# A change to a kernel

A Trainium2 kernel in raw Bass. Each change is traced through the code before it is run; then its result is given, and at the end why.

## The inputs

From the reference program:

~~~python
kernel_name = 'mk_adaln_d1_jaxref_r8_dee7d3'
~~~

The reference program's inputs, by name, type and shape:

~~~text
L0_attn_hidden_states: float32 [16, 256, 256]
L0_attn_wq_a: float32 [192, 256]
L0_attn_q_norm_w: float32 [192]
L0_attn_wq_b: float32 [3072, 192]
L0_attn_wkv_a: float32 [128, 256]
L0_attn_kv_norm_w: float32 [64]
L0_attn_wkv_b: float32 [4096, 64]
L0_attn_wo: float32 [256, 2048]
L0_ffn_router_weight: float32 [256]
L0_ffn_router_bias: float32 [1]
L0_ffn_w1: float32 [256, 1024]
L0_ffn_b1: float32 [1024]
L0_ffn_w2: float32 [1024, 256]
L0_ffn_b2: float32 [256]
L0_c: float32 [16, 256]
L0_wmod: float32 [256, 1536]
~~~

## The kernel

This version passes the check below. Parts that the changes do not touch are left out, as marked.

~~~python
from contextlib import ExitStack
import numpy as np
import concourse.bass as bass
from concourse import mybir
F32 = mybir.dt.float32
F32R = mybir.dt.float32r
ACT = mybir.ActivationFunctionType
ALU = mybir.AluOpType
P = 128
B, S, D = 16, 256, 256
NH, QL, KL, DR, DN, DV = 16, 192, 64, 64, 128, 128
DFF = 1024
NT = S // P
KD = D // P
NP = NH // 2
NG = NP // 4
# ... lines 17 to 19 left out
NF = DFF // P
# ... lines 21 to 28 left out
def adaln_layer(nc, x, q_norm_w, router_w, router_b, w1, b1, w2, b2, wmod, c_cols, wa_cols, wqn_rows, wqp_cols, wkv_rows,
                wo_cols, kw_both, ident_in, mask_in, rope_rows, rope_tokens, out):
    mod_rows = nc.dram_tensor("mod_rows", (B, 4 * D), F32, kind="Internal").ap()
    with ExitStack() as ctx:
# ... lines 33 to 36 left out
        banks = ctx.enter_context(nc.psum_tensor("bank", [P, 8, 512], F32))
        bank = [banks[:, i, :] for i in range(8)]
        x_sb = sb("x_sb", [P, B * NT * D])
        ident = sb("ident", [P, P])
# ... lines 41 to 56 left out
        act_hi = sb("act_hi", [P, NF * S], F32R, t_ctx)
        act_lo = sb("act_lo", [P, NF * S], F32R, t_ctx)
# ... lines 59 to 62 left out
        act_full = sb("act_full", [P, NF * S])
# ... lines 64 to 82 left out
        mod_g = sb("mod_g", [P, 2, D])
        h2 = sb("h2", [P, 2, NT * D])
        h2_n = sb("h2_n", [P, NT * D])
# ... lines 86 to 155 left out
        f_sum = sb("f_sum", [P, NT * D])
        f_mix = sb("f_mix", [P, NT * D])
        f_gate = sb("f_gate", [P, NT * D])
        f_out = sb("f_out", [P, 2, NT * D])
        f_wg = sb("f_wg", [P, NT * D])
        f_bw = sb("f_bw", [P, NT * D])
        f_rest = sb("f_rest", [P, NT * D])
# ... lines 163 to 212 left out
        a_qgen = sem("a_qgen")
        a_rot = sem("a_rot")
        a_latq = sem("a_latq")
# ... lines 216 to 231 left out
        ld_ffn = [sem("ld_w1"), sem("ld_w2")]
        ld_ffn_small = sem("ld_ffn_small")
        ld_modh = [sem("ld_modh_even"), sem("ld_modh_odd")]
        ld_modg = [sem("ld_modg_even"), sem("ld_modg_odd")]
# ... lines 236 to 242 left out
        f_h2 = sem("f_h2")
        f_rout = sem("f_rout")
        f_tanh = sem("f_tanh")
        f_summed = sem("f_summed")
        f_ht = sem("f_ht")
# ... lines 248 to 250 left out
        f_act = sem("f_act")
        f_lo = sem("f_lo")
        f_down = sem("f_down")
        f_mixed = sem("f_mixed")
        f_half = sem("f_half")
        f_own = sem("f_own")
        f_weight = sem("f_weight")
        f_bias = sem("f_bias")
        f_scaled_last = sem("f_scaled_last")
        f_gated = sem("f_gated")
        f_done = sem("f_done")
# ... lines 262 to 279 left out
        def last_batches(b, n):
            return isinstance(b, int) and b + n >= B
        block = ctx.enter_context(nc.Block())
        @block.sync
        def _(sp):
# ... lines 285 to 292 left out
            sp.dma_start(ident[:, :], ident_in).then_inc(ld_ident, 16)
# ... lines 294 to 318 left out
            def load_g(b, slot):
                sp.dma_start(mod_g[:, slot, :], mod_rows[bass.ds(b, 1), 3 * D:4 * D].broadcast_to([P, D])).then_inc(ld_modg[slot], 16)
# ... lines 321 to 329 left out
            sp.dma_start(w1_nat.rearrange("p (k n) -> p k n", k=KD), w1.rearrange("(k p) n -> p k n", p=P)).then_inc(ld_ffn[0], 16)
            sp.dma_start(w2_nat.rearrange("p (k n) -> p k n", k=NF), w2.rearrange("(k p) n -> p k n", p=P)).then_inc(ld_ffn[1], 16)
            def next_h(b, slot):
                sp.wait_ge(f_h2, b + 1)
                load_h(b + 2, slot)
            def next_g(b, slot):
                sp.wait_ge(f_gated, b + 1)
                load_g(b + 2, slot)
            def store(b, slot):
                sp.wait_ge(f_done, b + 1)
# ... lines 340 to 352 left out
            for t in range(NT):
                sp.wait_ge(f_done, B + t)
# ... lines 355 to 358 left out
        def _(pe):
# ... lines 360 to 374 left out
            def turn_x(n):
# ... lines 376 to 380 left out
                for k in range(KD):
                    for t in range(NT):
                        last = nc.tensor.transpose(bank[0][:, k * S + t * P:k * S + t * P + P],
                                                   xhat[:, n % 2, t * D + k * P:t * D + k * P + P], ident[:, :])
                last.then_inc(p_ht, 1)
            def project_x(n, t):
# ... lines 387 to 391 left out
                for k in range(KD):
                    c0 = k * S + t * P
                    last = mm(bank[2 + 2 * (n % 2) + t][:, 0:WA], h_t[:, n % 2, c0:c0 + P], wa_t[:, k * WA:k * WA + WA],
                              start=(k == 0), stop=(k == KD - 1))
                last.then_inc(p_proj, 1)
            def turn_q(n):
# ... lines 398 to 403 left out
                for t in range(NT):
                    nc.tensor.transpose(to[:, t * P:t * P + P], qn[:, n % 2, t * P:t * P + P], ident[:, :])
                nc.tensor.transpose(to[:, S:S + P], qn[:, n % 2, S:NT * QL], ident[:, :]).then_inc(p_tq, 1)
            def turn_k(n):
# ... lines 408 to 410 left out
                for t in range(NT):
                    last = nc.tensor.transpose(bank[6][:, t * P:t * P + P], keys[:, n % 2, t, :], ident[:, :])
# ... lines 413 to 444 left out
            def modulation(n):
# ... lines 446 to 450 left out
                for k in range(KD):
                    last = mm(bank[7][0:B, :], silu_t[:, k * B:k * B + B], wmod_late[:, k, n * 512:n * 512 + 512],
                              start=(k == 0), stop=(k == KD - 1))
                last.then_inc(s_mod, 1)
            def queries(b, p):
                if p == 0:
                    pe.wait_ge(q_hi_done, 2 * (b + 1))
                if later(b, 1) or p >= 1:
                    pe.wait_ge(a_latq, NP * b + p)
                else:
                    pe.wait_ge(p_hsb, B)
                w = [slice(p * 256 + tile * P, p * 256 + tile * P + P) for tile in range(2)]
# ... lines 463 to 472 left out
                last.then_inc(a_qgen, 1)
            def scores(b, p, first=False):
# ... lines 475 to 478 left out
                for j in range(2):
                    if not first:
# ... lines 481 to 486 left out
            def turn_probs(b, p):
                u = NP * b + p
                pe.wait_ge(a_norm, u + 1)
                for j in range(2):
                    if later(b, 1) or p >= 1:
                        pe.wait_ge(a_pt[j], u)
                    for n in range(3):
                        last = nc.tensor.transpose(bank[3 + j][:, n * P:n * P + P], probs[:, p % 2, j, n * P:n * P + P], ident[:, :])
                    last.then_inc(a_ptr, 1)
            def weigh(b, g):
                n2 = NG * b + g
# ... lines 498 to 511 left out
            def project(b, g, half, pairs):
                n2 = NG * b + g
                pe.wait_ge(a_olo, 2 * n2 + half + 1)
                if g == 0 and half == 0:
                    if later(b, 1):
                        pe.wait_ge(a_gated, b)
                    else:
                        pe.wait_ge(p_kq, B)
                for i in pairs:
                    w = slice((4 * g + 2 * half + i) * D, (4 * g + 2 * half + i) * D + D)
                    for t in range(NT):
                        last = three(bank[7][:, t * D:t * D + D], (o_hi[:, i * S + t * P:i * S + t * P + P], o_lo[:, i * S + t * P:i * S + t * P + P]),
                                     (wout_hi[:, w], wout_lo[:, w]), g == 0 and half == 0 and i == 0 and t == 0,
                                     g == NG - 1 and half == 1 and i == 1, skip_group_check=True)
                if 1 in pairs:
                    last.then_inc(a_out, 1)
            def before(b, p, lag):
# ... lines 529 to 534 stand in the diff
                    if first and p == 0:
                        turn_q(B - 1)
                        turn_k(B - 1)
                    if not first or p >= 2:
                        turn_probs(*before(b, p, 2))
                    if p + 2 < NP:
                        queries(b, p + 2)
                    elif not last:
# ... lines 543 to 548 stand in the diff
                        project(*group(b, p, 7), 1, (0,))
                    if p % 4 == 0 and not first:
                        project(*group(b, p, 8), 1, (1,))
            def turn_h(b, slot):
# ... lines 553 to 559 stand in the diff
                for j in range(2):
                    f = 2 * g + j
                    for k in range(KD):
                        w = slice(k * DFF + f * P, k * DFF + f * P + P)
                        last = three(bank[g][:, j * S:j * S + S], (w1_hi[:, w], w1_lo[:, w]),
                                     (h2_hi[:, k * S:k * S + S], h2_lo[:, k * S:k * S + S]), k == 0, k == KD - 1)
# ... lines 566 to 591 left out
                    turn_k(b - 1)
            turn_q(B - 2)
            turn_k(B - 2)
            attention(0, first=True)
# ... lines 596 to 604 stand in the diff
            weigh(B - 1, NG - 1)
            up_first(2)
            project(B - 1, NG - 1, 0, (0, 1))
            up_first(3)
            project(B - 1, NG - 1, 1, (0, 1))
            leave(pe, "tensor")
            def down(b, slot, first=False):
                if not first:
                    pe.wait_ge(f_summed, b)
                for g in range(NF // 2):
                    if first:
                        pe.wait_ge(f_w, NF // 2 + g + 1)
                    pe.wait_ge(f_lo, (NF // 2) * b + g + 1)
                    for f in (2 * g, 2 * g + 1):
                        for t in range(NT):
                            a = slice(f * S + t * P, f * S + t * P + P)
                            done = three(bank[4 + t][:, 0:D], (act_hi[:, a], act_lo[:, a]),
                                         (w2_hi[:, f * D:f * D + D], w2_lo[:, f * D:f * D + D]), f == 0, f == NF - 1)
                    if g == 1:
                        turn_h(b + 1, 1 - slot)
                done.then_inc(f_down, 1)
            def up(b):
                pe.wait_ge(f_hsplit, b + 1)
                for g in range(NF // 2):
                    pe.wait_ge(f_act, (b - 1) * (NF // 2) + g + 1)
                    up_part(b, g)
            def down_last():
                b = B - 1
                pe.wait_ge(f_summed, b)
# ... lines 634 to 640 stand in the diff
                    done.then_inc(f_half, 1)
            down(0, 0, first=True)
            with pe.Fori(0, (B - 2) // 2) as i:
                for slot in range(2):
# ... lines 645 to 649 left out
        def _(dve):
# ... lines 651 to 666 left out
            v.tensor_tensor(silu_t[:, :], c_t[:, :], sig_t[:, :], ALU.mult).then_inc(silu_done, 1)
            def statistics(i, part=0, parts=1):
# ... lines 669 to 671 left out
                for n in range(n0 + part * size, n0 + part * size + size):
                    last = v.bn_stats(bn_raw[:, n, :], x_sb[:, n * D:n * D + D])
# ... lines 674 to 676 left out
            def moments(i):
                c = slice(*GROUPS[i])
                even, odd = bn_raw[:, c, 0:3], bn_raw[:, c, 3:6]
                v.tensor_tensor(tok_mean[:, c], even[:, :, 1], odd[:, :, 1], ALU.add)
                v.tensor_tensor(tok_gap[:, c], even[:, :, 1], odd[:, :, 1], ALU.subtract)
                link(v.tensor_tensor(tok_m2[:, c], even[:, :, 2], odd[:, :, 2], ALU.add))
                link(v.scalar_tensor_tensor(out=tok_gap2[:, c], in0=tok_gap[:, c], scalar=0.25, in1=tok_gap[:, c],
                                            op0=ALU.mult, op1=ALU.mult))
                link(v.scalar_tensor_tensor(out=tok_shift[:, c], in0=tok_m2[:, c], scalar=1.0 / D, in1=tok_gap2[:, c],
                                            op0=ALU.mult, op1=ALU.add))
                v.tensor_scalar_add(tok_var[:, c], tok_shift[:, c], LN_EPS).then_inc(var_done, 1)
            def shift(i):
                c = slice(*GROUPS[i])
                dve.wait_ge(rstd_done, i + 1)
                link(v.scalar_tensor_tensor(out=tok_shift[:, c], in0=tok_mean[:, c], scalar=-0.5, in1=tok_rstd[:, c],
                                            op0=ALU.mult, op1=ALU.mult))
            def normed(n):
                if n >= 2:
                    dve.wait_ge(p_ht, n - 1)
                for t in range(NT):
                    g = n * NT + t
                    last = v.tensor_scalar(xhat[:, n % 2, t * D:t * D + D], x_sb[:, g * D:g * D + D],
                                           tok_rstd[:, g:g + 1], tok_shift[:, g:g + 1], ALU.mult, ALU.add)
                last.then_inc(p_xhat, 1)
            def rows(n):
# ... lines 702 to 710 left out
                for c0, n0, n1 in ((0, 0, P), (S, P, QL)):
                    v.tensor_tensor(qn[:, s, c0:c0 + NT * (n1 - n0)].rearrange("p (t c) -> p t c", t=NT), src[:, :, n0:n1],
                                    r[:, :, 0:1].broadcast_to([P, NT, n1 - n0]), ALU.mult)
                v.tensor_tensor(keys[:, s, :, 0:KL], src[:, :, QL:QL + KL], r[:, :, 1:2].broadcast_to([P, NT, KL]), ALU.mult)
                v.tensor_tensor(kr_cos[:, s, :, :], src[:, :, r0:r2], rope_tok[:, :, 0:DR], ALU.mult)
                v.tensor_tensor(kr_sin[:, s, :, 0:DR // 2], src[:, :, r1:r2], rope_tok[:, :, DR:DR + DR // 2], ALU.mult)
                v.tensor_tensor(kr_sin[:, s, :, DR // 2:DR], src[:, :, r0:r1], rope_tok[:, :, DR + DR // 2:2 * DR],
                                ALU.mult).then_inc(p_rows, 1)
# ... lines 719 to 723 left out
            def absorb(b):
                kind, m = fold(b)
                src = bank[7]
                if kind == 0:
                    dve.wait_ge(s_wq_hi, m + 1)
                    v.scalar_tensor_tensor(out=lat_part(wq_lo0[:, :], m), in0=src[:, 0:S].rearrange("p (n c) -> p n c", n=2), scalar=qw[:, 0:1],
                                           in1=lat_part(wq_hi0[:, :].bitcast(F32), m), op0=ALU.mult, op1=ALU.subtract)
                    v.scalar_tensor_tensor(out=lat_part(wq_hl1[KW1:P, :], m), in0=src[0:KW1, S:2 * S].rearrange("p (n c) -> p n c", n=2),
                                           scalar=qw[0:KW1, 1:2], in1=lat_part(wq_hl1[0:KW1, :].bitcast(F32), m),
                                           op0=ALU.mult, op1=ALU.subtract).then_inc(s_wq_lo, 1)
                if kind == 1:
                    dve.wait_ge(s_wout_hi, m + 1)
                    w = slice(2 * m * D, 2 * m * D + 2 * D)
                    v.scalar_tensor_tensor(out=wout_lo[:, w], in0=src[:, :], scalar=kw_col[:, 0:1], in1=wout_hi[:, w].bitcast(F32),
                                           op0=ALU.mult, op1=ALU.subtract).then_inc(s_wout_free, 1)
            def pe_low(i):
# ... lines 740 to 743 left out
                v.scalar_tensor_tensor(out=pe_part(lo, g), in0=nat[:, g * NP // 2:(g + 1) * NP // 2, :], scalar=w,
                                       in1=pe_part(hi.bitcast(F32), g), op0=ALU.mult, op1=ALU.subtract).then_inc(pe_lo_done, 1)
# ... lines 746 to 748 left out
            def split_q(b, part):
                dve.wait_ge(q_hi_done, 2 * b + part + 1)
                if part == 0:
                    last = v.tensor_tensor(q_lo0[:, :], qn_t0[:, bass.ds(b * S, S)], q_hi0[:, :].bitcast(F32), ALU.subtract)
                else:
                    for t in range(NT):
                        row, col = slice(t * KW1, t * KW1 + KW1), slice(t * P, t * P + P)
                        last = v.tensor_tensor(q_lo1[0:KW1, col], qn_t1[row, bass.ds(b * P, P)], q_hi1[row, col].bitcast(F32), ALU.subtract)
                last.then_inc(q_split, 1)
            def masked(b, p):
                u = NP * b + p
                if not isinstance(b, int) or u >= 2:
                    dve.wait_ge(a_exp, 2 * (u - 1))
                for j in range(2):
# ... lines 763 to 765 left out
                    v.tensor_tensor_reduce(out=o[:, 0:P], in0=s[:, 0:P], in1=mask_pad[:, P:2 * P], scale=-SCALE, scalar=3.0e38,
                                           op0=ALU.add, op1=ALU.min, accum_out=m[:, 2 * j:2 * j + 1])
                    v.tensor_tensor_reduce(out=o[:, P:SCORE], in0=s[:, P:SCORE], in1=mask_pad[:, :], scale=-SCALE, scalar=3.0e38,
                                           op0=ALU.add, op1=ALU.min, accum_out=m[:, 2 * j + 1:2 * j + 2]).then_inc(a_masked, 1)
            def rotate(b, p):
                u = NP * b + p
                dve.wait_ge(a_qgen, u + 1)
                if not isinstance(b, int) or u >= 2:
                    dve.wait_ge(a_query, u - 1)
                src = bank[0][:, S:2 * S]
                v.tensor_tensor(pe_cos[:, p % 2, :], src, rope[:, 0:S], ALU.mult)
                v.stream_shuffle(pe_rot[:, p % 2, :], src, SWAP16).then_inc(a_rot, 1)
            def keep_pt(b, p):
                u = NP * b + p
                dve.wait_ge(a_ptr, 2 * u + 1)
                if not isinstance(b, int) or u >= 4:
                    dve.wait_ge(a_pv, NG * b + p // 4)
                v.tensor_copy(pt[:, p % 4, 0, :], bank[3][:, 0:SCORE]).then_inc(a_pt[0], 1)
            def invert(b, p):
                u = NP * b + p
                dve.wait_ge(a_exp, 2 * (u + 1))
                if not isinstance(b, int) or u >= 2:
                    dve.wait_ge(a_norm, u - 1)
                v.reciprocal(row_inv[:, p % 2, :], row_sum[:, p % 2, :]).then_inc(a_inv, 1)
            def split_o(b, g, half):
                dve.wait_ge(a_ohi, 2 * (NG * b + g) + half + 1)
                v.tensor_tensor(o_lo[:, :], bank[5 + half][:, :], o_hi[:, :].bitcast(F32), ALU.subtract).then_inc(a_olo, 1)
            def gate(b, t):
                if t == 0:
                    dve.wait_ge(a_out, 2 * NG * (b + 1))
                    dve.wait_ge(gate_loaded, 16 * (b + 1))
                    dve.wait_ge(gated_free, b + 1)
                last = v.tensor_tensor(gated[:, t * D:t * D + D], bank[7][:, t * D:t * D + D], gate_a[:, :], ALU.mult)
                if t == NT - 1:
                    last.then_inc(a_gated, 1)
            def before(b, p, lag):
                return (b, p - lag) if p >= lag else (b - 1, p - lag + NP)
            def group(b, p, lag):
# ... lines 804 to 817 stand in the diff
                    if p + 2 < NP:
                        rotate(b, p + 2)
                    elif not last:
                        rotate(b + 1, p + 2 - NP)
                    if last and p == 0:
                        variance(0)
                    if last and p == 2:
# ... lines 825 to 834 stand in the diff
                        split_q(b + 1, 0)
                        split_q(b + 1, 1)
            def chain(b, n, ins):
                ins.then_inc(vec_step, 1)
                dve.wait_ge(vec_step, 2 * b + base + n)
            def variance(b):
                if isinstance(b, int) and b == B - 1:
                    dve.wait_ge(gated_free, B + 1)
                for t in range(NT):
                    last = v.bn_stats(f_bn[:, t, :], x_sb[:, bass.ds((b * NT + t) * D, D)])
# ... lines 845 to 850 left out
            def normed2(b, first=False):
                dve.wait_ge(f_rstd_done, b + 1)
                v.scalar_tensor_tensor(out=f_shift[:, :], in0=f_stat[:, :, 0], scalar=-1.0, in1=f_rstd[:, :],
                                       op0=ALU.mult, op1=ALU.mult).then_inc(f_shifted, 1)
                if not first:
                    dve.wait_ge(f_scaled, b)
                dve.wait_ge(f_shifted, b + 1)
                for t in range(NT):
                    last = v.tensor_scalar(h2_n[:, t * D:t * D + D], x_sb[:, bass.ds((b * NT + t) * D, D)],
                                           f_rstd[:, t:t + 1], f_shift[:, t:t + 1], ALU.mult, ALU.add)
                last.then_inc(f_xhat, 1)
            def low_w(n):
                dve.wait_ge(f_hi_w, n + 1)
                g = n % (NF // 2)
                if n < NF // 2:
                    v.tensor_tensor(w1_part(w1_lo[:, :], g), w1_part(w1_nat, g), w1_part(w1_hi[:, :].bitcast(F32), g),
                                    ALU.subtract).then_inc(f_w, 1)
                else:
                    v.tensor_tensor(w2_part(w2_lo[:, :], g), w2_part(w2_nat, g), w2_part(w2_hi[:, :].bitcast(F32), g),
                                    ALU.subtract).then_inc(f_w, 1)
# ... lines 871 to 876 stand in the diff
                v.tensor_tensor(act_lo[:, a], act_full[:, a], act_hi[:, a].bitcast(F32), ALU.subtract).then_inc(f_lo, 1)
            statistics(0)
            shift(0)
            normed(0)
# ... lines 881 to 921 left out
                rows(b)
            keep_k(B - 2)
            base = step[0]
            attention(0, first=True)
# ... lines 926 to 937 stand in the diff
                split_o(B - 1, NG - 1, half)
            leave(dve, "vector")
            def score(b, slot):
                dve.wait_ge(f_h2, b + 1)
                if not isinstance(b, int) or b >= 2:
                    dve.wait_ge(f_tanh, b - 1)
                carry_wait()
                for t in range(NT):
                    last = v.tensor_tensor_reduce(out=rout_junk[:, t, :], in0=h2[:, slot, t * D:t * D + D], in1=rw_row[:, :],
                                                  scale=1.0, scalar=0.0, op0=ALU.mult, op1=ALU.add,
                                                  accum_out=rout[:, slot, t:t + 1])
                last.then_inc(f_rout, 1)
            def mix(b, slot):
                dve.wait_ge(f_down, b + 1)
                if not isinstance(b, int) or b >= 1:
                    dve.wait_ge(f_gated, b)
                for t in range(NT):
                    v.tensor_tensor(f_sum[:, t * D:t * D + D], bank[4 + t][:, 0:D], b2_row[:, :], ALU.add)
                dve.wait_ge(f_tanh, b + 1)
                last = v.tensor_scalar(rout_w[:, slot, :], rout_t[:, slot, :], 1.0, 0.5, ALU.add, ALU.mult)
                last.then_inc(f_summed, 1)
                dve.wait_ge(f_summed, b + 1)
                for t in range(NT):
                    last = v.scalar_tensor_tensor(out=f_mix[:, t * D:t * D + D], in0=f_sum[:, t * D:t * D + D],
                                                  scalar=rout_w[:, slot, t:t + 1], in1=h2[:, slot, t * D:t * D + D],
                                                  op0=ALU.mult, op1=ALU.add)
                last.then_inc(f_mixed, 1)
            def finish_last():
                dve.wait_ge(f_tanh, B)
                v.tensor_scalar(rout_w[:, 1, :], rout_t[:, 1, :], 1.0, 0.5, ALU.add, ALU.mult).then_inc(f_summed, 1)
                dve.wait_ge(f_summed, B)
                dve.wait_ge(ld_modg[1], 16 * (B // 2))
                for t in range(NT):
                    last = v.tensor_scalar(f_wg[:, t * D:t * D + D], mod_g[:, 1, :], rout_w[:, 1, t:t + 1], None, ALU.mult)
                last.then_inc(f_weight, 1)
                dve.wait_ge(f_weight, 1)
                wide = b2_row[:, :].rearrange("p (a d) -> p a d", a=1).broadcast_to([P, NT, D])
# ... lines 975 to 982 stand in the diff
                    col = slice(t * D, t * D + D)
                    dve.wait_ge(f_half, t + 1)
                    v.tensor_tensor(f_mix[:, col], bank[4 + t][:, 0:D], f_wg[:, col], ALU.mult).then_inc(f_scaled_last, 1)
                    dve.wait_ge(f_scaled_last, t + 1)
                    v.tensor_tensor(f_out[:, 1, col], f_mix[:, col], f_rest[:, col], ALU.add).then_inc(f_done, 1)
            def products(b):
                split_act(b, 0)
                if not last_batches(b, 2):
# ... lines 991 to 997 stand in the diff
                    normed2(b + 2)
# ... lines 999 to 1004 stand in the diff
            products(0)
            for t in range(NT):
                gate(B - 1, t)
            enter(dve, "vector", 1)
            dve.wait_ge(ld_ffn_small, 16 * 4)
# ... lines 1010 to 1016 stand in the diff
                feed(2 * i + 1, 1)
            feed(B - 4, 0)
            feed(B - 3, 1)
# ... lines 1020 to 1023 left out
        def _(act):
# ... lines 1025 to 1027 left out
            act.dma_start(x_sb[:, n0 * D:n1 * D].rearrange("p (n d) -> p n d", d=D),
# ... lines 1029 to 1037 left out
            def modulated(n):
# ... lines 1039 to 1043 left out
                for k in range(KD):
# ... lines 1045 to 1081 left out
            def round_q(b, part):
                src = bass.ds(b * S, S)
                if isinstance(b, int) and b == 0:
                    act.wait_ge(p_kq, 1)
                if part == 0:
                    if not isinstance(b, int) or b >= 1:
                        act.wait_ge(a_qgen, NP * b)
# ... lines 1089 to 1094 left out
            def swap_key(b, half):
                if half == 0 and (not isinstance(b, int) or b >= 2):
                    act.wait_ge(a_score, 2 * NP * (b - 1))
                if isinstance(b, int) and b == 0:
                    act.wait_ge(p_kk, 1)
                own, other = slice(half * 64, half * 64 + 64), slice(64 - half * 64, P - half * 64)
                a(key_sw[own, bass.ds((b % 2) * S, S)], key_t[other, bass.ds(b * S, S)], ACT.Copy).then_inc(k_swapped, 1)
            def latent_rows(b, p):
                u = NP * b + p
                act.wait_ge(a_rot, u + 1)
                if not isinstance(b, int) or u >= 2:
# ... lines 1106 to 1108 left out
                a(query[64:128, p % 2, S:2 * S], src[64:128, 0:S], ACT.Copy).then_inc(a_latq, 1)
            def exps(b, p, j):
                u = NP * b + p
                if j == 0 and (not isinstance(b, int) or u >= 2):
# ... lines 1113 to 1115 left out
                for t, c in enumerate((slice(0, P), slice(P, SCORE))):
# ... lines 1117 to 1120 left out
            def keep_pt(b, p):
                u = NP * b + p
                act.wait_ge(a_ptr, 2 * u + 2)
                if not isinstance(b, int) or u >= 4:
                    act.wait_ge(a_pv, NG * b + p // 4)
                a(pt[:, p % 4, 1, :], bank[4][:, 0:SCORE], ACT.Copy).then_inc(a_pt[1], 1)
            def keep_latent(b):
                if not isinstance(b, int) or b >= 1:
                    act.wait_ge(a_pv, NG * b)
# ... lines 1130 to 1133 left out
            def round_o(b, g, half):
                n2 = NG * b + g
                act.wait_ge(a_pv, n2 + 1)
                if not isinstance(b, int) or n2 >= 1 or half:
                    act.wait_ge(a_out, 2 * n2 + half)
                a(o_hi[:, :], bank[5 + half][:, :], ACT.Copy).then_inc(a_ohi, 1)
            def before(b, p, lag):
                return (b, p - lag) if p >= lag else (b - 1, p - lag + NP)
            def group(b, p, lag):
                return (b, (p - lag) // 4) if p >= lag else (b - 1, (p - lag + NP) // 4)
            def attention(b, first=False, last=False):
                for p in range(NP):
                    if p + 1 < NP:
# ... lines 1147 to 1156 stand in the diff
                        keep_q(B - 1)
                    exps(b, p, 0)
                    if p in (0, 4) and not last:
                        swap_key(b + 1, p // 4)
                    if p == 5 and not last:
# ... lines 1162 to 1172 stand in the diff
                    act.wait_ge(f_up, (NF // 2) * b)
                a(h2_hi[:, :], bank[0 if first else 6][:, :], ACT.Copy).then_inc(f_hhi, 1)
            def high_w(n):
                g = n % (NF // 2)
                if n < NF // 2:
                    a(w1_part(w1_hi[:, :], g), w1_part(w1_nat, g), ACT.Copy).then_inc(f_hi_w, 1)
                else:
                    a(w2_part(w2_hi[:, :], g), w2_part(w2_nat, g), ACT.Copy).then_inc(f_hi_w, 1)
# ... lines 1181 to 1200 left out
                    swap_key(0, b - 7)
            keep_q(B - 2)
            keep_latent(0)
            attention(0, first=True)
# ... lines 1205 to 1212 stand in the diff
                high_w(4 + n)
            round_o(B - 1, NG - 1, 0)
            a(warm[:, :], half_neg[:, 0:1], ACT.Gelu_apprx_tanh)
            round_o(B - 1, NG - 1, 1)
            leave(act, "scalar")
            def gelus(b, first=False):
                if first:
                    act.wait_ge(f_w, NF // 2)
                else:
                    act.wait_ge(f_down, b)
                for g in range(NF // 2):
# ... lines 1224 to 1229 stand in the diff
            def router(b, slot):
                act.wait_ge(f_rout, b + 1)
                if not isinstance(b, int) or b >= 2:
                    act.wait_ge(f_mixed, b - 1)
                a(rout_t[:, slot, :], rout[:, slot, :], ACT.Tanh, bias=rb_col[:, 1:2], scale=0.5).then_inc(f_tanh, 1)
            gelus(0, True)
# ... lines 1236 to 1243 stand in the diff
                    router(2 * i + 2 + slot, slot)
            gelus(B - 1)
        @block.gpsimd
        def _(pool):
# ... lines 1248 to 1256 left out
            def token_rstd(i):
                c = slice(*GROUPS[i])
                pool.wait_ge(var_done, i + 1)
                g.tensor_tensor(tok_rstd[:, c], tok_var[:, c], half_neg[:, c], ALU.pow).then_inc(rstd_done, 1)
            def scale_kv(n):
# ... lines 1262 to 1265 left out
                g.tensor_tensor(part, part, kw_row[:, :].rearrange("p (a c) -> p a c", a=1).broadcast_to([P, 4, KL]),
                                ALU.mult).then_inc(kv_scaled, 1)
            def rms(n):
                s = n % 2
                pool.wait_ge(p_sq, 2 * n + 2)
                link(g.tensor_tensor(rms_var[:, s, :], sumsq[:, s, :], rms_eps[:, :], ALU.add))
# ... lines 1272 to 1274 left out
            def finish_keys(n):
# ... lines 1276 to 1278 left out
                for t in range(NT):
# ... lines 1280 to 1282 left out
                    last = g.tensor_tensor(dst, runs(kr_cos[:, s, t, :]), runs(kr_sin[:, s, t, :]), ALU.add)
                last.then_inc(p_norm, 1)
            def limited_gates(part):
# ... lines 1286 to 1295 left out
                if part == 2:
                    link(g.tensor_tensor(up, up, side, ALU.mult))
                if part == 3:
                    link(g.tensor_scalar(side, raw[:, 0::3, :], 0.0, None, ALU.is_lt))
                if part == 4:
                    link(g.tensor_tensor(down, down, side, ALU.mult))
                if part == 5:
                    link(g.tensor_tensor(lim[:, 0::3, :], up, down, ALU.add))
                if part == 6:
                    g.tensor_scalar(lim[:, 1, :], raw[:, 2, :], 1.0, None, ALU.add)
                    g.tensor_copy(lim[:, 2, :], raw[:, 1, :]).then_inc(mod_out_done, 1)
            base_u = B + 1 + 7
            def finish_rope(b, p):
                u = NP * b + p
                pool.wait_ge(a_rot, u + 1)
                g.tensor_tensor(pe_rot[:, p % 2, :], pe_rot[:, p % 2, :], rope[:, S:2 * S], ALU.mult).then_inc(pool_step, 1)
                done = 2 * u + base_u - (1 if isinstance(b, int) and u == 0 else 0)
                pool.wait_ge(pool_step, done + 1)
                pool.wait_ge(a_latq, u + 1)
                g.tensor_tensor(query[0:64, p % 2, S:2 * S], pe_rot[0:64, p % 2, :], pe_cos[0:64, p % 2, :], ALU.add).then_inc(pool_step, 1)
                pool.wait_ge(pool_step, done + 2)
                g.tensor_tensor(query[64:128, p % 2, 0:S], pe_rot[64:128, p % 2, :], pe_cos[64:128, p % 2, :], ALU.add).then_inc(a_query, 1)
                pool.wait_ge(a_query, u + 1)
            def normalise(b, p):
# ... lines 1320 to 1322 left out
                for t, (c0, n) in enumerate(((0, P), (P, S))):
                    part = probs[:, p % 2, :, c0:c0 + n]
                    last = g.tensor_tensor(part, part, inv[:, :, t:t + 1].broadcast_to([P, 2, n]), ALU.mult)
                last.then_inc(a_norm, 1)
            def rstd(b):
                pool.wait_ge(f_var_done, b + 1)
                g.tensor_tensor(f_rstd[:, :], f_var[:, :], half_neg[:, 0:NT], ALU.pow).then_inc(f_rstd_done, 1)
            def scale_rows(b, slot, nth):
                pool.wait_ge(ld_modh[slot], 16 * nth)
                pool.wait_ge(f_xhat, b + 1)
                for t in range(NT):
                    last = g.tensor_tensor(h2_m[:, t * D:t * D + D], h2_n[:, t * D:t * D + D], mod_h[:, slot, 0:D], ALU.mult)
                last.then_inc(f_scaled, 1)
            def shift_rows(b, slot):
                pool.wait_ge(f_scaled, b + 1)
                if not isinstance(b, int) or b >= 2:
                    pool.wait_ge(f_mixed, b - 1)
                for t in range(NT):
                    last = g.tensor_tensor(h2[:, slot, t * D:t * D + D], h2_m[:, t * D:t * D + D], mod_h[:, slot, D:2 * D], ALU.add)
                last.then_inc(f_h2, 1)
                pool.wait_ge(f_h2, b + 1)
            def add_out(b):
                pool.wait_ge(a_gated, b + 1)
                rows = x_sb[:, bass.ds(b * NT * D, NT * D)]
                g.tensor_tensor(rows, rows, gated[:, :], ALU.add).then_inc(gated_free, 1)
                pool.wait_ge(gated_free, b + 2)
            def attention(b, first=False, last=False):
                for p in range(NP):
                    if p + 1 < NP:
                        finish_rope(b, p + 1)
                    elif not last:
# ... lines 1354 to 1360 stand in the diff
                    if last and p == 2:
# ... lines 1362 to 1369 stand in the diff
            rms(0)
            for b in range(B):
                if b == B - 2:
                    pool.wait_ge(ld_rope, 32)
# ... lines 1374 to 1385 left out
                if b in (4, 5, 6, 8, 9, 10, 11):
                    limited_gates((4, 5, 6, 8, 9, 10, 11).index(b))
            attention(0, first=True)
            with pool.Fori(1, B - 1) as b:
# ... lines 1390 to 1395 stand in the diff
                pool.wait_ge(ld_modg[slot], 16 * (before + 1))
                if not isinstance(before, int) or before:
                    pool.wait_ge(stored[slot], 16 * before)
                for t in range(NT):
                    last = g.tensor_tensor(f_gate[:, t * D:t * D + D], f_mix[:, t * D:t * D + D], mod_g[:, slot, :], ALU.mult)
                last.then_inc(f_gated, 1)
                pool.wait_ge(f_gated, b + 1)
                g.tensor_tensor(f_out[:, slot, :], f_gate[:, :], x_sb[:, bass.ds(b * NT * D, NT * D)], ALU.add).then_inc(f_done, 1)
                pool.wait_ge(f_done, b + 1)
            def ahead(b, slot, nth):
                rstd(b)
                scale_rows(b, slot, nth)
            def two_steps(i):
# ... lines 1409 to 1413 left out
                if not isinstance(i, int) or i < B // 2 - 2:
# ... lines 1415 to 1417 left out
            ahead(2, 0, 2)
            add_out(B - 1)
            enter(pool, "gpsimd", 1)
            two_steps(0)
# ... lines 1422 to 1436 stand in the diff
    rows = [DN + half * 32 + g * 16 + j for half, g in RUNS for j in range(16)]
    heads = wq_b.reshape(NH, DN + DR, QL)
    return {"c_cols": c.reshape(B, KD, P).transpose(2, 1, 0).reshape(P, KD * B),
            "wa_cols": np.concatenate([wq_a, wkv_a]).reshape(WA, KD, P).transpose(2, 1, 0).reshape(P, KD * WA),
# ... lines 1441 to 1445 left out
def shape_constants():
# ... lines 1447 to 1455 left out
    return {"ident": np.eye(P, dtype=f), "mask": masks, "rope_rows": rows.astype(f), "rope_tokens": tokens.astype(f)}
def kernel(**inputs):
# ... lines 1458 to 1462 left out
    given["L0_ffn_b1"] = given["L0_ffn_b1"].reshape(NF, P).T
# ... lines 1464 to 1472 left out
~~~

## The check

Each version is built for the chip and then run in the instruction-level simulator with its race detector on. The run must end, and the outputs must be finite and agree with the reference within bounds. A version can fail by a data race, a semaphore race, a deadlock, NaN or inf, wrong values, a read of memory that it has not written, or a refusal by the build. The simulator fills memory that was never written with NaN and refuses most reads of bytes that still belong to an earlier tile.

## Change 1, to the kernel above

~~~diff
--- before.py
+++ after.py
@@ -529,6 +529,14 @@
                 return (b, p - lag) if p >= lag else (b - 1, p - lag + NP)
             def group(b, p, lag):
                 return (b, (p - lag) // 4) if p >= lag else (b - 1, (p - lag + NP) // 4)
+            def turn_first():
+                pe.wait_ge(f_h2, 1)
+                pe.wait_ge(a_latq, NP * B)
+                for k in range(KD):
+                    for t in range(NT):
+                        last = nc.tensor.transpose(bank[0][:, k * S + t * P:k * S + t * P + P],
+                                                   h2[:, 0, t * D + k * P:t * D + k * P + P], ident[:, :])
+                last.then_inc(f_ht, 1)
             def attention(b, first=False, last=False):
                 for p in range(NP):
                     scores(b, p, first and p == 0)
@@ -543,6 +551,8 @@
                         queries(b + 1, p + 2 - NP)
                     if p % 4 == 1 and (not first or p >= 5):
                         weigh(*group(b, p, 5))
+                    if last and p == 6:
+                        turn_first()
                     if p % 4 == 2 and (not first or p >= 6):
                         project(*group(b, p, 6), 0, (0, 1))
                     if p % 4 == 3 and (not first or p >= 7):
@@ -553,7 +563,7 @@
                 pe.wait_ge(f_h2, b + 1)
                 for k in range(KD):
                     for t in range(NT):
-                        last = nc.tensor.transpose(bank[0 if isinstance(b, int) and b == 0 else 6][:, k * S + t * P:k * S + t * P + P],
+                        last = nc.tensor.transpose(bank[6][:, k * S + t * P:k * S + t * P + P],
                                                    h2[:, slot, t * D + k * P:t * D + k * P + P], ident[:, :])
                 last.then_inc(f_ht, 1)
             def up_part(b, g):
@@ -596,9 +606,8 @@
             with pe.Fori(1, B - 1) as b:
                 attention(b)
             attention(B - 1, last=True)
-            turn_h(0, 0)
+            project(B - 1, NG - 2, 1, (1,))
             turn_probs(B - 1, NP - 2)
-            project(B - 1, NG - 2, 1, (1,))
             up_first(0)
             turn_probs(B - 1, NP - 1)
             up_first(1)
@@ -634,7 +643,7 @@
                 for t in range(NT):
                     for f in range(NF):
                         if t == 0:
-                            pe.wait_ge(f_lo, (NF // 2) * b + f // 2 + 1)
+                            pe.wait_ge(f_lo, (NF // 2) * b + f // 2 + 1 + (1 if f == NF - 1 else 0))
                         a = slice(f * S + t * P, f * S + t * P + P)
                         done = three(bank[4 + t][:, 0:D], (act_hi[:, a], act_lo[:, a]),
                                      (w2_hi[:, f * D:f * D + D], w2_lo[:, f * D:f * D + D]), f == 0, f == NF - 1)
@@ -804,14 +813,18 @@
                 return (b, (p - lag) // 4) if p >= lag else (b - 1, (p - lag + NP) // 4)
             def attention(b, first=False, last=False):
                 for p in range(NP):
+                    if last and p >= NP - 2:
+                        invert(b, p - 1)
+                        split_o(b, 0, p - NP + 2)
                     masked(b, p)
                     if first and p == 0:
                         keep_k(B - 1)
                     if not first or p >= 1:
-                        invert(*before(b, p, 1))
+                        if not last or p < NP - 2:
+                            invert(*before(b, p, 1))
                     if p == 5 and not first:
                         gate(b - 1, 1)
-                    if p % 4 in (2, 3) and (not first or p >= 6):
+                    if p % 4 in (2, 3) and (not first or p >= 6) and (not last or p < NP - 2):
                         split_o(*group(b, p, 4 + p % 4), p % 4 - 2)
                     if not first or p >= 2:
                         keep_pt(*before(b, p, 2))
@@ -825,10 +838,10 @@
                         normed2(0, True)
                     if last and p == 5:
                         variance(1)
+                    if last and p == NP - 2:
+                        low_w(0)
                     if last and p == NP - 1:
-                        normed2(1)
-                        low_w(0)
-                        low_w(1)
+                        split_h(0)
                     if p == 4 and not first:
                         gate(b - 1, 0)
                     if p == 5 and not last:
@@ -871,6 +884,10 @@
             def split_h(b):
                 dve.wait_ge(f_hhi, b + 1)
                 v.tensor_tensor(h2_lo[:, :], bank[0 if isinstance(b, int) and b == 0 else 6][:, :], h2_hi[:, :].bitcast(F32), ALU.subtract).then_inc(f_hsplit, 1)
+            def split_last(f):
+                dve.wait_ge(f_act, (NF // 2) * B + f - NF + 2)
+                a = slice(f * S, f * S + S)
+                v.tensor_tensor(act_lo[:, a], act_full[:, a], act_hi[:, a].bitcast(F32), ALU.subtract).then_inc(f_lo, 1)
             def split_act(b, g):
                 dve.wait_ge(f_act, (NF // 2) * b + g + 1)
                 a = slice(g * 512, g * 512 + 512)
@@ -926,12 +943,13 @@
             with dve.Fori(1, B - 1) as b:
                 attention(b)
             attention(B - 1, last=True)
+            keep_pt(B - 1, NP - 2)
             invert(B - 1, NP - 1)
-            split_h(0)
+            low_w(1)
             low_w(2)
+            keep_pt(B - 1, NP - 1)
             low_w(3)
-            keep_pt(B - 1, NP - 2)
-            keep_pt(B - 1, NP - 1)
+            normed2(1)
             for n in range(4):
                 low_w(4 + n)
             for half in range(2):
@@ -975,8 +993,9 @@
                 v.tensor_tensor(f_bw[:, :].rearrange("p (t d) -> p t d", t=NT), f_wg[:, :].rearrange("p (t d) -> p t d", t=NT), wide,
                                 ALU.mult).then_inc(f_bias, 1)
                 dve.wait_ge(f_bias, 1)
-                dve.wait_ge(f_own, 1)
-                v.tensor_tensor(f_rest[:, :], f_bw[:, :], f_sum[:, :], ALU.add).then_inc(f_bias, 1)
+                dve.wait_ge(f_own, 2)
+                dve.wait_ge(f_gated, B - 1)
+                v.tensor_tensor(f_rest[:, :], f_bw[:, :], h2_n[:, :], ALU.add).then_inc(f_bias, 1)
                 dve.wait_ge(f_bias, 2)
                 dve.wait_ge(stored[1], 16 * (B // 2 - 1))
                 for t in range(NT):
@@ -991,7 +1010,11 @@
                     variance(b + 2)
                 split_act(b, 1)
                 split_act(b, 2)
-                split_act(b, 3)
+                if last_batches(b, 1):
+                    split_last(NF - 2)
+                    split_last(NF - 1)
+                else:
+                    split_act(b, 3)
                 if not last_batches(b, 1):
                     split_h(b + 1)
                 if not last_batches(b, 2):
@@ -999,6 +1022,9 @@
             def feed(b, slot, last=False):
                 mix(b - 1, 1 - slot)
                 products(b)
+                if isinstance(b, int) and b == 1:
+                    score(1, 1)
+                    dve.wait_ge(f_rout, 2)
                 if not last:
                     score(b + 1, 1 - slot)
             dve.wait_ge(f_w, NF)
@@ -1010,7 +1036,6 @@
             v.tensor_scalar(rb_col[:, 1:2], rb_col[:, 0:1], 0.5, None, ALU.mult)
             score(0, 0)
             dve.wait_ge(f_rout, 1)
-            score(1, 1)
             feed(1, 1)
             with dve.Fori(1, B // 2 - 2) as i:
                 feed(2 * i, 0)
@@ -1147,10 +1172,18 @@
                         latent_rows(b, p + 1)
                     elif not last:
                         latent_rows(b + 1, 0)
+                    if last and p == NP - 2:
+                        act.wait_ge(a_qgen, NP * B)
+                        act.wait_ge(ld_ffn[0], 16)
+                        high_w(0)
                     if p % 4 in (2, 3) and (not first or p >= 6):
                         round_o(*group(b, p, 4 + p % 4), p % 4 - 2)
                     if p == 2 and not first:
                         keep_latent(b)
+                    if last and p == NP - 2:
+                        high_w(1)
+                    if last and p == NP - 1:
+                        round_h(0, True)
                     if not first or p >= 2:
                         keep_pt(*before(b, p, 2))
                     if first and p == 0:
@@ -1162,11 +1195,6 @@
                         round_q(b + 1, 0)
                         round_q(b + 1, 1)
                     exps(b, p, 1)
-                    if last and p >= NP - 2:
-                        act.wait_ge(a_qgen, NP * B)
-                        act.wait_ge(ld_ffn[0], 16)
-                        for n in range(2):
-                            high_w(2 * (p - NP + 2) + n)
             def round_h(b, first=False):
                 act.wait_ge(f_ht, b + 1)
                 if not first:
@@ -1205,8 +1233,9 @@
             with act.Fori(1, B - 1) as b:
                 attention(b)
             attention(B - 1, last=True)
-            round_h(0, True)
             keep_pt(B - 1, NP - 2)
+            high_w(2)
+            high_w(3)
             keep_pt(B - 1, NP - 1)
             act.wait_ge(ld_ffn[1], 16)
             for n in range(4):
@@ -1224,6 +1253,8 @@
                     act.wait_ge(f_up, (NF // 2) * b + g + 1)
                     for j in range(2):
                         f = 2 * g + j
+                        if f == NF - 1 and isinstance(b, int) and b == B - 1:
+                            last.then_inc(f_act, 1)
                         for dst in (act_hi, act_full):
                             last = a(dst[:, f * S:f * S + S], bank[g][:, j * S:j * S + S], ACT.Gelu_apprx_tanh, bias=b1_col[:, f:f + 1])
                     last.then_inc(f_act, 1)
@@ -1236,8 +1267,14 @@
             round_h(1)
             enter(act, "scalar", 1)
             router(0, 0)
+            gelus(1)
+            round_h(2)
             router(1, 1)
-            with act.Fori(0, (B - 2) // 2) as i:
+            router(2, 0)
+            gelus(2)
+            round_h(3)
+            router(3, 1)
+            with act.Fori(1, (B - 2) // 2) as i:
                 for slot in range(2):
                     gelus(2 * i + 1 + slot)
                     round_h(2 * i + 2 + slot)
@@ -1354,7 +1391,7 @@
                         finish_rope(b + 1, 0)
                     if not first or p >= 1:
                         normalise(b, p - 1) if p else normalise(b - 1, NP - 1)
-                    if p == 6 and not first:
+                    if p == (7 if last else 6) and not first:
                         add_out(b - 1)
                     if last and p == 1:
                         rstd(0)
@@ -1362,8 +1399,6 @@
                         scale_rows(0, 0, 1)
                     if last and p == 4:
                         shift_rows(0, 0)
-                    if last and p == 6:
-                        rstd(1)
             pool.sem_inc(gated_free, 1)
             for i in range(3):
                 token_rstd(i)
@@ -1390,6 +1425,7 @@
                 attention(b)
             attention(B - 1, last=True)
             normalise(B - 1, NP - 1)
+            rstd(1)
             leave(pool, "gpsimd")
             def finish(b, slot, before):
                 pool.wait_ge(f_mixed, b + 1)
@@ -1422,15 +1458,13 @@
             with pool.Fori(1, B // 2 - 2) as i:
                 two_steps(i)
             two_steps(B // 2 - 2)
+            pool.wait_ge(ld_modg[1], 16 * (B // 2))
+            for t in range(NT):
+                last = g.tensor_tensor(h2_n[:, t * D:t * D + D], h2[:, 1, t * D:t * D + D], mod_g[:, 1, :], ALU.mult)
+            last.then_inc(f_own, 1)
+            pool.wait_ge(f_own, 1)
+            g.tensor_tensor(h2_n[:, :], h2_n[:, :], x_sb[:, (B - 1) * NT * D:B * NT * D], ALU.add).then_inc(f_own, 1)
             finish(B - 2, 0, B // 2 - 1)
-            pool.wait_ge(ld_modg[1], 16 * (B // 2))
-            pool.wait_ge(f_summed, B - 1)
-            for t in range(NT):
-                last = g.tensor_tensor(f_gate[:, t * D:t * D + D], h2[:, 1, t * D:t * D + D], mod_g[:, 1, :], ALU.mult)
-            last.then_inc(f_gated, 1)
-            pool.wait_ge(f_gated, B)
-            pool.wait_ge(f_mixed, B - 1)
-            g.tensor_tensor(f_sum[:, :], f_gate[:, :], x_sb[:, (B - 1) * NT * D:B * NT * D], ALU.add).then_inc(f_own, 1)
 INS = ['L0_attn_hidden_states', 'L0_attn_q_norm_w', 'L0_ffn_router_weight', 'L0_ffn_router_bias', 'L0_ffn_w1', 'L0_ffn_b1', 'L0_ffn_w2',
        'L0_ffn_b2', 'L0_wmod']
 def laid_out(c, wq_a, wkv_a, wq_b, wkv_b, wo, kv_norm):
~~~

### Trace

1. Hunks in order.
- PE `turn_first`, called at `last and p == 6`: writes `bank[0]`, reads `h2` slot 0, waits `f_h2` and `a_latq`, increments `f_ht`.
- `turn_h` always uses bank 6. The tail of PE drops `turn_h(0, 0)` and runs `project` before `turn_probs`.
- `down_last`: the `f_lo` wait is one higher for f = 7.
- DVE last attention: `invert` and `split_o` come before `masked` at p = 6, 7; `low_w(0)` at p = 6; `split_h(0)` at p = 7.
- New `split_last`; DVE tail reordered; `f_rest` reads `h2_n` after `f_own` 2 and `f_gated` B-1.
- `products(B-1)` uses `split_last`; `score(1, 1)` moves into `feed(1, 1)`.
- ACT: `high_w(0)` and `high_w(1)` move earlier within p = 6 of attention, and `round_h(0, True)` moves into attention; `high_w(2)` and `high_w(3)` follow it; an extra `f_act` increment; first router trip peeled.
- Pool: `add_out(B-2)` at p = 7, `rstd(1)` after `normalise(B-1, 7)`, final own term built in `h2_n`.

2. Does `turn_first` overwrite `bank[0]` while it is being read? `rotate(B-1, 7)` reads `bank[0][:, S:2*S]` and increments `a_rot`. `latent_rows(B-1, 7)` waits `a_rot` at u+1 and its last copy increments `a_latq` to 8·16 = 128 = `NP * B`. `turn_first` waits for exactly that, which covers both readers. The last `queries` call, for p = 7, stands at PE p = 5. No later write into bank 0 comes before `up_first(0)`.

3. Is h2 ready, and can the PE block? `shift_rows(0, 0)` is at pool p = 4 and increments `f_h2` to 1. `latent_rows(B-1, 7)` is the first ACT call of p = 6. Neither needs PE work later than p = 5. `f_ht` becomes 1, then `turn_h(1)` in `down(0)` makes it 2, so the `b + 1` waits keep their meaning.

4. Does the new DVE order at p = 6 deadlock? `invert(15, 5)` needs `exps(15, 5, 1)`, which needs `masked(15, 5)`, already issued. `split_o(15, 0, 0)` needs `round_o(15, 0, 0)` on ACT. Before that, ACT waits `a_qgen` 128 (PE p = 5) and `ld_ffn[0]`. `round_o` waits `a_pv` 31 (n2 = 30), given by `weigh(15, 0)` at PE p = 5, and `a_out` 60. PE p = 4 of this batch finishes the last projection of batch 14, giving 60. None of these needs `masked(15, 6)`.

5. The same at p = 7. `invert(15, 6)` needs `exps(15, 6, 1)`. On ACT that follows `keep_pt(15, 4)`, fed by PE `turn_probs(15, 4)`, which stands before `turn_first`. `split_o(15, 0, 1)` needs `round_o` half 1, which waits `a_out` 61. That comes from `project(15, 0, 0, (0, 1))` at PE p = 6, which needs only `a_olo` 61 from DVE p = 6 and `a_gated` 15 from `gate(14, 1)` at p = 5. `masked(15, 7)` then runs. No cycle.

6. `round_h(0, True)` on ACT at p = 7 waits `f_ht` 1, and `split_h(0)` on DVE at p = 7 waits `f_hhi` 1. The second read of bank 0 is thus ordered after the first, so there is no ACT/DVE collision. `up_first`'s own waits are left out; it still follows the same `f_hsplit` and `f_w` producers.

7. Tail after attention.
- PE: project half 1 (`a_olo` 62, DVE p = 7), then `turn_probs(15, 6)`, fed by pool `normalise(15, 6)` at p = 7, which stands before `add_out`.
- DVE: `keep_pt(6)`, `invert(7)`, `low_w(1)` (`f_hi_w` 2), `low_w(2)` (3).
- ACT: `keep_pt(6)`, then `high_w(2)` and `high_w(3)`. The `low_w` order is 0 to 7, so `f_w` counts the same pieces as before.
- `keep_pt(7)` needs `turn_probs(7)`, after `up_first(0)`, which needs pieces already made.
- `normed2(1)` waits `f_rstd_done` 2. Pool reaches `rstd(1)` after `normalise(15, 7)`, fed by `invert(7)`. This closes.

8. Can `rstd(1)` overwrite `f_rstd` under `normed2(0)`? Pool waited for `f_xhat` 1 in `scale_rows(0, 0, 1)`, which follows all those reads. `f_var` is covered by `f_var_done` 2.

9. Is `add_out(14)` at p = 7 late for anyone? `gate(15, 0)` waits `gated_free` 16 = 1 + 15 calls, after attention. That count is met with the call at p = 7.

10. Early weight writes. `high_w(0)` now comes before `exps(15, 6, ·)` but behind the same `a_qgen` and `ld_ffn[0]` waits. `low_w(0)` follows it through `f_hi_w`. The addresses of `w1_hi` and `w1_lo` are left out, and so are those of `h2_hi` and `h2_lo`; the printed wait `act.wait_ge(a_qgen, NP * B)` covers the reads by `queries`, and it is kept ahead of every such write. `f_ht` 1 likewise follows all `queries` on PE.

11. Counts for the last batch. Before it `f_act` = 60. Groups 0 to 2 give 63. In group 3, `last.then_inc(f_act, 1)` is attached before f = 7's activations exist, so it lands on f = 6's `act_full` write: 64. The end gives 65. `split_last(6)` waits 64 + 6 - 8 + 2 = 64; `split_last(7)` waits 65. `f_lo` goes 63, 64, 65. `down_last` with b = 15 waits 64 for f = 6 and 60 + 3 + 1 + 1 = 65 for f = 7. All agree, and the slices of 256 columns match f·S. The `f_act` waits in `up(b)` reach at most 60. Each instruction carries one increment.

12. Router and score. DVE is now `score(0)`, mix(0), products(1), `score(1, 1)`, wait `f_rout` 2, `score(2, 0)`. ACT is router 0, `gelus(1)`, `round_h(2)`, router 1, router 2, `gelus(2)`, `round_h(3)`, router 3, then the loop from i = 1. Could products(1) wait on router 1? `split_h(2)` needs `round_h(2)`, which precedes router 1. mix(0) needs `f_tanh` 1 only. mix(1) needs `f_tanh` 2, after `f_rout` 2 from feed(1). `score(2)` waits `f_tanh` 1, protecting `rout` slot 0. router 2 waits `f_mixed` 1. h2 slot 1 is overwritten for batch 3 only after `f_mixed` 2, and mix(1) follows `score(1, 1)` in the DVE queue, which is strict FIFO by the Trainium skill's TensorE page; completion is further fixed by `dve.wait_ge(f_rout, 2)`. `carry_wait` is left out, so nothing can be read from it.

13. Pool's final term. Is `h2_n` free? Its last DVE writer is `normed2(15)`, waited through `f_xhat` 16; its last reader is pool's `scale_rows(15)`, whose `f_scaled` 16 is waited in `shift_rows`. `h2` slot 1 holds batch 15: `finish(14)`, formerly between, does not write h2. `mod_g` slot 1: `ld_modg[1]` 128 needs `load_g(15, 1)`, behind `f_gated` 14 from `finish(13)`. The printed SP helpers for batch 13 ask nothing of `finish(14)`; their call order is left out. The two pool instructions are separated by the `f_own` 1 wait, as the GPSIMD page requires when another core's output could be read.

14. DVE `finish_last` waits `f_own` 2 before reading `h2_n`. It writes `f_mix` later, which `finish(14)` reads; `dve.wait_ge(f_gated, B - 1)` = 15 is met by exactly that read's increment. `finish(14)` needs `f_mixed` 15 from mix(14), issued in `feed(15)`, earlier in the DVE queue. `f_gated` now ends at 15, and printed waits ask at most 15. `f_done` still ends at 15 + 2, matching `B + t`. Value: `f_bw` + h2·g + x, then + bank·`f_wg`, as before.

15. Weighing. Every moved wait has its producer earlier, and the changed totals (`f_act`, `f_lo`, `f_own`, `f_gated`) match their waits. The riskiest access is the write of `bank[0]` inside attention, closed by `pe.wait_ge(a_latq, NP * B)`. The remaining risk lies in unseen buffer aliasing and in SP's order. The forecast is a pass.

Verdict before the run: it passes the check (chance of passing: 84 in 100).

### Result

The version failed with a semaphore race.

~~~text
SemaphoreRace: DVE (I-3710) increments semaphore 207:f_done from 15 to 16 and is not ordered after SP (I-176)'s wait for it >= 15, which can be met by Pool (I-5581) (incremented it to 15) and also by this update: on hardware the wait may pass after either.
~~~

## Trying a fix

The message names `f_done`. Pool's increment to 15 is on the `f_out` add of `finish(B - 2, ...)`; SP's wait for 15 is `store` with b = 14; DVE's increment from 15 to 16 is the first `f_out` write in `finish_last`. Before the change, DVE's `f_own` wait followed `finish(14)`, including its `pool.wait_ge(f_done, b + 1)`. Change 1 moved both `f_own` increments ahead of `finish(14)`. The added `dve.wait_ge(f_gated, B - 1)` covers only the `f_gate` product, before the add that raises `f_done`. With 14 counted, DVE's increment could therefore supply the fifteenth and release the store of batch 14 early. Its increments must follow Pool's fifteenth. A DVE wait for `f_done` 15 before the final loop supplies that, also protects Pool's own wait, and leaves the early own term in place.

~~~diff
--- before.py
+++ after.py
@@ -999,4 +999,5 @@
                 dve.wait_ge(f_bias, 2)
                 dve.wait_ge(stored[1], 16 * (B // 2 - 1))
+                dve.wait_ge(f_done, B - 1)
                 for t in range(NT):
                     col = slice(t * D, t * D + D)
~~~

The new wait counts exactly Pool's 15 increments, so DVE's sixteenth and seventeenth are ordered after the ones that SP and Pool count. Totals stay the same. No cycle appears: `finish(14)` needs `f_mixed` 15, which `mix(14)` gives earlier in the DVE queue, and nothing from `finish_last`. The `f_own` increments share one producer, so they do not repeat the slip. What remains is a second fault hidden behind this one, in left-out lines. Chance of passing: 90 in 100.

The patched version passed the check.

The patched version passed the check, which bears out the cause; it was not run on a chip. The wait cures the fault and keeps the early own term. It gives up the overlap of the final `f_mix` and `f_out` writes with Pool's last add in `finish(14)`. The kept `f_gated` wait is no longer needed for `f_mix`, because Pool raises `f_done` to 15 only after its own wait for `f_gated` 15; it still holds back the `f_rest` add, which does not need it. "Moved both `f_own` increments" is inexact: before the change there was one.

## Why change 1 failed

An increment that a `>=` wait did not count is safe if ordered after that wait or after the increments it counted. Here the single `f_own` increment, standing after `finish(B - 2, 0, B // 2 - 1)`, gave the second order before the change.

A chip could be harmed: SP could store slot 0 before the last add of `finish(14)` lands. This is read from the code and was not run on a chip; the lines of `store` after its wait are left out.

The trace in hindsight. The forecast was wrong at step 14. It quoted `dve.wait_ge(f_gated, B - 1)` and showed correctly that it guards `f_mix`, then closed `f_done` with "still ends at 15 + 2, matching `B + t`". A final total says nothing about which engine supplies which step of the count. The question left unasked was what puts DVE's first increment after Pool's last.

Step 13 noticed that `finish(14)` used to stand between, but tested only the buffers `h2`, `mod_g` and `h2_n` and whether the `mod_g` load depends on `finish(14)`, not the order that `f_own` had carried. Step 15's use of matching totals to weigh the changed waits falls with it.

To carry over. When a change moves a signal by which one engine follows another, and both engines raise the same semaphore by equal steps, check each `>=` wait on that semaphore: every increment that the wait does not count should still come after the wait or after the increments that it counts. Matching totals do not show this.
